# A change to a kernel

A Trainium2 kernel in raw Bass. Each change is traced through the code before it is run; then its result is given, and at the end why.

## The inputs

From the reference program:

~~~python
kernel_name = 'mk_decoder_postln_d1_seqx_r4_8e2ea2'
~~~

The reference program's inputs, by name, type and shape:

~~~text
x: float32 [32, 256, 256]
ctx_1024: float32 [32, 77, 256]
L0_attn_w_qkv: float32 [256, 768]
L0_attn_b_qkv: float32 [768]
L0_attn_w_proj: float32 [256, 256]
L0_attn_b_proj: float32 [256]
L0_xattn_w_q: float32 [256, 1024]
L0_xattn_w_k: float32 [256, 1024]
L0_xattn_w_v: float32 [256, 1024]
L0_xattn_w_o: float32 [1024, 256]
L0_ffn_k0: bool [512, 1024]
L0_ffn_k1: bool [1024, 1024]
L0_ffn_k2: bool [1024, 256]
L0_ffn_s0: float32 []
L0_ffn_s1: float32 []
L0_ffn_s2: float32 []
~~~

## The kernel

This version passes the check below. Parts that the changes do not touch are left out, as marked.

~~~python
from contextlib import ExitStack
import concourse.bass as bass
from concourse import mybir
F32 = mybir.dt.float32
F32R = mybir.dt.float32r
F16 = mybir.dt.float16
BF16 = mybir.dt.bfloat16
U8 = mybir.dt.uint8
ALU = mybir.AluOpType
ACT = mybir.ActivationFunctionType
AX_X = mybir.AxisListType.X
P = 128
MASKED = -1e30
LOWEST = -3e38
EPS = 1e-5
def nth(i, per, k):
    return i * per + k
def decoder_layer(nc, x, ctx, w_qkv, b_qkv, w_proj, b_proj, w_q, w_k, w_v, w_o, k0, k1, k2, s0, s1, s2, out):
    B, S, D = x.shape
    SK = ctx.shape[1]
    H = 16
    HD = D // H
    XD = w_q.shape[1] // H
    F = k1.shape[0]
    KD = D // P
    TB = S // P
    NP = H // 2
    KX = w_q.shape[1] // P
    KF = F // P
    R1_SCALE = 1.0 / 16
    SELF_SCALE = float(HD) ** -0.5
    CROSS_SCALE = float(XD) ** -0.5
    L0_BANK = (1, 0, 1, 0)
    L1_BANK = (1, 0, 1, 0)
    ROW_M = 3 * HD
    KST = ROW_M + 1
    NQ = D // HD // 2
    with ExitStack() as stack:
        def sb(name, shape, dt):
            return stack.enter_context(nc.sbuf_tensor(name, shape, dt))
        def sem(name):
            return stack.enter_context(nc.semaphore(name))
# ... lines 43 to 48 left out
        wk = sb("wk", [P, KD, H * XD], F32)
        wv = sb("wv", [P, KD, H * XD], F32)
# ... lines 51 to 75 left out
        q_st = sb("q_st", [P, NP, S], F32R)
# ... lines 77 to 87 left out
        ct = sb("ct", [P, KD, SK + 1], F32)
# ... lines 89 to 99 left out
        r0_h = sb("r0_h", [P, KF, S], F16)
        r0_l = sb("r0_l", [P, KF, S], F16)
# ... lines 102 to 116 left out
        ps = stack.enter_context(nc.psum_tensor("ps", [P, 8, 512], F32))
# ... lines 118 to 134 left out
        pe_xt, pe_qk, pe_v, pe_x2t, pe_ct, pe_k2, pe_v2 = (sem("pe_" + n) for n in "xt qk v x2t ct k2 v2".split())
        pe_sq, pe_mt, pe_st, pe_pv, pe_pj, pe_x1t = (sem("pe_" + n) for n in "sq mt st pv pj x1t".split())
        pe_q2, pe_sq2, pe_mt2, pe_st2, pe_pv2, pe_iv, pe_wo = (
            sem("pe_" + n) for n in "q2 sq2 mt2 st2 pv2 iv wo".split())
        pe_z0, pe_z1, pe_z2 = (sem("pe_" + n) for n in "z0 z1 z2".split())
        a_xt, a_qk, a_x2t, a_ct, a_k2, a_v2, a_nm, a_p, a_o, a_oh, a_x1t, a_q2, a_nm2, a_p2, a_o2, a_ih, a_o2h, a_r0, a_r1, a_y3 = (
            sem("a_" + n) for n in "xt qk x2t ct k2 v2 nm p o oh x1t q2 nm2 p2 o2 ih o2h r0 r1 y3".split())
        d_xt, d_qk, d_v, d_x2t, d_k2, d_mx, d_rc, d_on, d_ol, d_y1, d_x1, d_x1t, d_q2, d_mx2, d_is, d_il = (
            sem("d_" + n) for n in "xt qk v x2t k2 mx rc on ol y1 x1 x1t q2 mx2 is il".split())
        d_o2, d_o2l, d_y2, d_x2, d_r0, d_r1, d_y3, d_out = (
            sem("d_" + n) for n in "o2 o2l y2 x2 r0 r1 y3 out".split())
# ... lines 146 to 154 left out
        def column_pieces(n, stage, dst):
            if n:
                return [(stage, dst[:])]
            pieces = [(stage[:, :, 2 * D:], dst[:, :, 2 * D:])]
            for kk in range(KD):
                for m in range(2 * KD):
                    src = stage[:, kk, (m // 2) * D:(m // 2 + 1) * D].rearrange("p (n e d) -> p e d n", e=2, d=HD)
                    pieces.append((src[:, m % 2], dst[:, kk, m * P:(m + 1) * P].rearrange("p (d n) -> p d n", n=NP)))
            return pieces
        qk_d = nc.dram_tensor("qk_scratch", [2, P, 2 * KD, S], F32, kind="Internal").ap()
# ... lines 165 to 176 left out
        def _(sp):
# ... lines 178 to 181 left out
            for m in range(2 * KD):
                src = b_qkv[(m // 2) * D:(m // 2 + 1) * D].rearrange("(p e d) -> e d p", e=2, d=HD)[m % 2]
                sp.dma_start(bias_qk[:, m:m + 1], src, allow_slow_non_contiguous=True).then_inc(small_in, 16)
            for b in range(TB):
                sp.dma_start(bias_v[:, b, :], b_qkv[2 * D:3 * D].partition_broadcast(P)).then_inc(small_in, 16)
# ... lines 187 to 191 left out
            sp.dma_start(kb1, k1.rearrange("(k p) n -> p k n", p=P)).then_inc(kb_in, 16)
            sp.dma_start(wk[:], w_k.rearrange("(k p) n -> p k n", p=P)).then_inc(wkv_in, 16)
            sp.dma_start(wv[:], w_v.rearrange("(k p) n -> p k n", p=P)).then_inc(wkv_in, 16)
            sp.wait_ge(w_low, 2)
            sp.dma_start(stage_q, w_q.rearrange("(k p) n -> p k n", p=P)).then_inc(w_in[2], 16)
# ... lines 197 to 199 left out
            def load(j):
                sp.wait_ge(pe_xt, nth(j, 1, 0))
                sp.wait_ge(g_xb, nth(j, 1, 0))
                sp.wait_ge(pe_ct, nth(j, 1, 0))
                sp.dma_start(x_in[:], x_rows[bass.ds(j * S, S), :].rearrange("(b p) d -> p b d", p=P))\
                  .then_inc(x_loaded, 16)
                sp.dma_start(c_in[:], ctx_rows[bass.ds(j * SK, SK), :]).then_inc(c_loaded, 16)
# ... lines 207 to 219 left out
            def stack_max(j):
                sp.wait_ge(a_nm, nth(j, 1, 1))
                sp.wait_ge(q_stacked, nth(j, 64, 64))
                for e in range(2):
                    sp.dma_start(q_st[64 * e + ROW_M:64 * e + ROW_M + 1, :, :].bitcast(F32),
                                 neg_max[e::2, :].bitcast(F32)).then_inc(max_stacked, 16)
            def attention(i, g, more=True):
                if more:
                    load(i + 1)
                for m in range(KD):
                    sp.wait_ge(a_o, nth(i, 2, m + 1))
                    for part, dst in ((1, s_c), (0, o_c)):
                        for e in range(2):
                            sp.dma_start(dst[64 * e:64 * e + 64, m, :], o_raw[part::2, 2 * m + e, :])\
                              .then_inc(o_packed[m], 16)
                if g is not None:
                    store(g)
                if more:
                    head_stacks(i + 1)
                    stack_max(i + 1)
            def store(f):
                sp.wait_ge(d_out, nth(f, 2, 2))
                sp.dma_start(out_rows[bass.ds(f * S, S), :].rearrange("(b p) d -> p b d", p=P), y3[:])\
                  .then_inc(stored, 16)
            head_stacks(0)
            stack_max(0)
            attention(0, None)
            attention(1, None)
            with sp.Fori(2, B - 1) as i:
                attention(i, i - 2)
            attention(B - 1, B - 3, more=False)
            store(B - 2)
            store(B - 1)
            sp.wait_ge(stored, 16 * B)
        @block.gpsimd
        def _(pool):
# ... lines 256 to 269 left out
            pool.wait_ge(const_pool, 9)
            for g in range(4):
                pool.memset(sum_col[:, g, g:g + 1], 1.0).then_inc(const_pool, 1)
            pool.memset(sum_col[:, 0, 4:32], 1.0).then_inc(const_pool, 1)
            pool.wait_ge(const_pool, 14)
            pool.wait_ge(small_in, 16 * 11)
            def biased(j):
                pool.wait_ge(x_loaded, nth(j, 16, 16))
                pool.tensor_tensor(xb[:], x_in[:], bias_p[:], ALU.add).then_inc(g_xb, 1)
            def attention(i, g, more=True):
                for n in range(NP):
                    pool.wait_ge(a_p, nth(i, NP, n + 1))
                    pool.sem_inc(passed_pool, 1)
                    diag = pr[:, n % 2, :, 0:2 * P].rearrange("p a (b q) -> p a b q", b=2)
                    pool.affine_select(out=diag, in_=diag, compare_op=ALU.is_ge, fill=0.0, base=0,
                                       pattern=[[0, 2], [0, 2], [1, P]], channel_multiplier=-1).then_inc(g_p, 1)
                    if n == 5 and g is not None:
                        inverse_deviation(2, g)
                inverse_deviation(0, i)
                if more:
                    biased(i + 1)
                inverse_deviation(1, i)
            def inverse_deviation(n, i):
                pool.wait_ge(d_ag[n], nth(i, 2, 2))
                pool.sem_inc(passed_pool, 1)
                pool.tensor_scalar(var_eps[:, n, :], mv[:, n, :, 1], EPS, None, ALU.add).then_inc(g_ve[n], 1)
                pool.wait_ge(g_ve[n], nth(i, 1, 1))
                pool.tensor_tensor(rstd[:, n, :], var_eps[:, n, :], minus_half[:], ALU.pow).then_inc(g_rs[n], 1)
            biased(0)
            attention(0, None)
            attention(1, None)
            with pool.Fori(2, B - 1) as i:
                attention(i, i - 2)
            attention(B - 1, B - 3, more=False)
            inverse_deviation(2, B - 2)
            inverse_deviation(2, B - 1)
        @block.scalar
        def _(act):
            for n, (stage, high_part, _) in enumerate(split):
                act.wait_ge(w_in[n], 16)
                pieces = column_pieces(n, stage, high_part)
                for src, dst in pieces:
                    last = act.activation(dst, src, ACT.Copy)
                last.then_inc(w_high, 1)
            act.wait_ge(small_in, 16 * 11)
            def relu(bank, r_h, pe_z, done, f, u):
                act.wait_ge(pe_z, nth(f, 4, u + 1))
                act.activation(r_h[:, 2 * u:2 * u + 2, :], ps[:, bank, :], ACT.Relu).then_inc(done, 1)
            def transposed_x(j):
                act.wait_ge(pe_xt, nth(j, 1, 1))
                act.activation(xt_h[:], ps[:, 4, :], ACT.Copy).then_inc(a_xt, 1)
                act.wait_ge(pe_ct, nth(j, 1, 1))
                act.activation(ct[:, :, 0:SK], ps[:, 5, 0:2 * P].rearrange("p (k t) -> p k t", k=2)[:, :, 0:SK],
                               ACT.Copy).then_inc(a_ct, 1)
            def queries_keys(j, u):
                act.wait_ge(pe_qk, nth(j, 2, u + 1))
                for m in (2 * u, 2 * u + 1):
                    act.activation(qk_h[:, m, :], ps[:, 6 + u, (m % 2) * S:(m % 2 + 1) * S], ACT.Identity,
                                   bias=bias_qk[:, m:m + 1]).then_inc(a_qk, 1)
            def cross_keys(j, n):
                act.wait_ge(pe_k2, nth(j, 2, n + 1))
                src = ps[:, 4 + n, :].rearrange("p (m t) -> p m t", m=4)
                for e in range(2):
                    act.activation(kbd_h[64 * e:64 * e + 64, 4 * n:4 * n + 4, e, 0:SK],
                                   src[64 * e:64 * e + 64, :, 0:SK], ACT.Copy).then_inc(a_k2, 1)
            def negated_max(j):
                act.wait_ge(pe_mt, nth(j, 1, 1))
                act.activation(neg_max[:], ps[0:H, 4, 0:S], ACT.Copy, scale=-1.0).then_inc(a_nm, 1)
            def cross_values(j):
                for n in range(2):
                    act.wait_ge(pe_v2, nth(j, 2, n + 1))
                    act.activation(v2[:, n * 512:(n + 1) * 512], ps[0:SK, n, :], ACT.Copy).then_inc(a_v2, 1)
            def residual(f, first_f):
                act.wait_ge(d_x2, nth(f, 2, 2))
                if not first_f:
                    act.wait_ge(stored, nth(f, 16, 0))
                act.activation(y3[:], x2[:], ACT.Copy).then_inc(a_y3, 1)
            def attention(i, first, f, first_f=False, more=True):
                for n in range(NP):
                    act.wait_ge(pe_st, nth(i, NP, n + 1))
                    if n >= 2:
                        act.wait_ge(pe_pv, nth(i, NP, n - 1))
                    b = 4 + 2 * (n % 2)
                    act.activation(pr[:, n % 2, :, :], ps[:, b:b + 2, P:512], ACT.Exp, scale=SELF_SCALE)\
                       .then_inc(a_p, 1)
                    if n == 4 and not first:
                        transposed_x2(f)
                    if n == 6 and not first:
                        relu(L0_BANK[0], r0_h, pe_z0, a_r0, f, 0)
                    if n == NP - 1 and more:
                        transposed_x(i + 1)
                    if n in (4, NP - 1):
                        m = n // 6
                        act.wait_ge(pe_pv, nth(i, NP, 4 * m + 4))
                        act.activation(o_raw[:, 2 * m:2 * m + 2, :], ps[:, 2 + m, :], ACT.Copy).then_inc(a_o, 1)
                if not first:
                    relu(L0_BANK[1], r0_h, pe_z0, a_r0, f, 1)
                act.wait_ge(d_on, nth(i, 2, 1))
                act.activation(o_h[:, 0, :], o_c[:, 0, :], ACT.Copy).then_inc(a_oh, 1)
                if not first:
                    relu(L0_BANK[2], r0_h, pe_z0, a_r0, f, 2)
                if more:
                    queries_keys(i + 1, 0)
                if not first:
                    relu(L0_BANK[3], r0_h, pe_z0, a_r0, f, 3)
                if more:
                    queries_keys(i + 1, 1)
                act.wait_ge(d_on, nth(i, 2, 2))
                act.activation(o_h[:, 1, :], o_c[:, 1, :], ACT.Copy).then_inc(a_oh, 1)
                if not first:
                    residual(f, first_f)
                    relu(L1_BANK[0], r1_h, pe_z1, a_r1, f, 0)
# ... lines 382 to 384 left out
                for u in range(4):
                    act.wait_ge(pe_q2, nth(i, 4, u + 1))
                    act.activation(q2_h[:, 2 * u:2 * u + 2, :], ps[:, 6 + u % 2, :], ACT.Copy).then_inc(a_q2, 1)
                    if u >= 2 and not first:
                        relu(L1_BANK[u], r1_h, pe_z1, a_r1, f, u)
                act.wait_ge(pe_mt2, nth(i, 1, 1))
# ... lines 391 to 393 left out
                for u in range(5):
                    if u < 4:
                        for e in range(2):
                            act.wait_ge(pe_st2, nth(i, 8, 2 * u + e + 1))
                            if u >= 2:
                                act.wait_ge(pe_pv2, nth(i, 4, u - 1))
                            act.activation(probs[0:SK, 2 * (u % 2) + e, :], ps[0:SK, 4 + 2 * (u % 2) + e, :],
                                           ACT.Exp, scale=CROSS_SCALE).then_inc(a_p2, 1)
                    if u >= 1:
                        act.wait_ge(pe_pv2, nth(i, 4, u))
                        act.activation(o2[:, 2 * u - 2:2 * u, :], ps[:, 2, :], ACT.Copy).then_inc(a_o2, 1)
                if more:
                    cross_keys(i + 1, 0)
                act.wait_ge(d_is, nth(i, 1, 1))
                act.activation(inv_h[:], inv_s, ACT.Copy).then_inc(a_ih, 1)
# ... lines 409 to 418 left out
            def transposed_x2(f):
                act.wait_ge(pe_x2t, nth(f, 1, 1))
                act.activation(x2t_h[:], ps[:, 0, :], ACT.Copy).then_inc(a_x2t, 1)
# ... lines 422 to 440 left out
        def _(dve):
# ... lines 442 to 459 left out
            def split_low(n):
                stage, high_part, low_part = split[n]
                dve.wait_ge(w_high, n + 1)
                for (src, dst), (_, top) in zip(column_pieces(n, stage, low_part), column_pieces(n, stage, high_part)):
                    last = dve.tensor_tensor(dst, src, top.bitcast(F32), ALU.subtract)
                last.then_inc(w_low, 1)
# ... lines 466 to 478 left out
            def layer_norm_stats(n, y, i):
                for b in range(TB):
                    dve.bn_stats(stats[:, n, b, :], y[:, b, :]).then_inc(d_bn[n], 1)
                for b in range(TB):
                    dve.wait_ge(d_bn[n], nth(i, 2, b + 1))
                    dve.sem_inc(passed_dve, 1)
                    dve.bn_aggr(mv[:, n, b, :], stats[:, n, b, :]).then_inc(d_ag[n], 1)
            def layer_norm_apply(n, dst, y, done, i):
                dve.wait_ge(g_rs[n], nth(i, 1, 1))
                for b in range(TB):
                    dve.tensor_scalar(dst[:, b, :], y[:, b, :], mv[:, n, b, 0:1], rstd[:, n, b:b + 1],
                                      ALU.subtract, ALU.mult).then_inc(done, 1)
            def relu_low(bank, r_h, r_l, high_done, done, f, u):
                dve.wait_ge(high_done, nth(f, 4, u + 1))
                dve.scalar_tensor_tensor(r_l[:, 2 * u:2 * u + 2, :], ps[:, bank, :].rearrange("p (a t) -> p a t", a=2),
                                         0.0, r_h[:, 2 * u:2 * u + 2, :], ALU.max, ALU.subtract).then_inc(done, 1)
            def self_max(i, h):
                dve.wait_ge(pe_sq, nth(i, H, h + 1))
                bank = h % 2
                for b, keys in enumerate((slice(0, P), slice(S, 2 * S))):
                    k = 2 * h + b
                    width = (b + 1) * P
                    if not (isinstance(i, int) and i == 0 and k < 4):
                        dve.wait_ge(d_mx, nth(i, 2 * H, k - 3))
                    dve.sem_inc(passed_dve, 1)
                    dve.tensor_tensor_reduce(out=junk[:, h % 2, b * P:b * P + width], in0=ps[:, bank, keys],
                                             in1=causal[:, b * P:b * P + width], scale=1.0, scalar=LOWEST,
                                             op0=ALU.add, op1=ALU.max, accum_out=row_max[:, b, h:h + 1])\
                       .then_inc(d_mx, 1)
            def transposed_x(j):
                dve.wait_ge(a_xt, nth(j, 1, 1))
                dve.tensor_tensor(xt_l[:].rearrange("p a b -> p (a b)"), ps[:, 4, :],
                                  xt_h[:].rearrange("p a b -> p (a b)").bitcast(F32), ALU.subtract).then_inc(d_xt, 1)
            def queries_keys(j, m):
                dve.wait_ge(a_qk, nth(j, 4, 2 * (m // 2) + 2))
                dve.scalar_tensor_tensor(qk_l[:, m, :], ps[:, 6 + m // 2, (m % 2) * S:(m % 2 + 1) * S],
                                         bias_qk[:, m:m + 1], qk_h[:, m, :].bitcast(F32),
                                         ALU.add, ALU.subtract).then_inc(d_qk, 1)
            def self_values(j):
                dve.wait_ge(pe_v, nth(j, 1, 1))
                dve.tensor_tensor(v[:, :, :, 0::2].rearrange("p b h d -> p (b h) d"),
                                  ps[:, 5, :].rearrange("p (m d) -> p m d", d=HD),
                                  bias_v[:].rearrange("p b (h d) -> p (b h) d", d=HD), ALU.add).then_inc(d_v, 1)
            def self_output(i, m):
                dve.wait_ge(o_packed[m], nth(i, 64, 64))
                dve.reciprocal(s_c[:, m, :], s_c[:, m, :]).then_inc(d_rc, 1)
                dve.wait_ge(d_rc, nth(i, 2, m + 1))
                dve.tensor_tensor(o_c[:, m, :], o_c[:, m, :], s_c[:, m, :], ALU.mult).then_inc(d_on, 1)
            def self_output_low(i, m):
                dve.wait_ge(a_oh, nth(i, 2, m + 1))
                dve.tensor_tensor(o_l[:, m, :], o_c[:, m, :], o_h[:, m, :].bitcast(F32), ALU.subtract).then_inc(d_ol, 1)
            def cross_keys(j, n):
                for e in range(2):
                    dve.wait_ge(a_k2, nth(j, 4, 2 * n + e + 1))
                    rows = slice(64 * e, 64 * e + 64)
                    dve.tensor_tensor(k2_l[rows, 4 * n:4 * n + 4, 0:SK],
                                      ps[:, 4 + n, :].rearrange("p (m t) -> p m t", m=4)[rows, :, 0:SK],
                                      kbd_h[rows, 4 * n:4 * n + 4, e, 0:SK].bitcast(F32), ALU.subtract)\
                       .then_inc(d_k2, 1)
            def attention(i, first, f, g, more=True):
                if not first:
                    layer_norm_apply(1, x2, x2, d_x2, f)
                if g is not None:
                    ffn_sum(g)
                if not first:
                    transposed_x2(f)
                if g is not None:
                    ffn_norm(g)
                if not first:
                    relu_low(L0_BANK[0], r0_h, r0_l, a_r0, d_r0, f, 0)
                if more:
                    transposed_x(i + 1)
                self_output(i, 0)
                self_output_low(i, 0)
                if not first:
                    for u in range(1, 4):
                        relu_low(L0_BANK[u], r0_h, r0_l, a_r0, d_r0, f, u)
                if more:
                    queries_keys(i + 1, 0)
                    queries_keys(i + 1, 1)
                self_output(i, 1)
                self_output_low(i, 1)
                if more:
                    queries_keys(i + 1, 2)
                    queries_keys(i + 1, 3)
# ... lines 564 to 568 left out
                layer_norm_stats(0, x1, i)
                if not first:
                    relu_low(L1_BANK[0], r1_h, r1_l, a_r1, d_r1, f, 0)
                layer_norm_apply(0, x1, x1, d_x1, i)
                if not first:
                    relu_low(L1_BANK[1], r1_h, r1_l, a_r1, d_r1, f, 1)
                dve.wait_ge(a_x1t, nth(i, 1, 1))
                dve.tensor_tensor(xt_l[:].rearrange("p a b -> p (a b)"), ps[:, 3, :],
                                  xt_h[:].rearrange("p a b -> p (a b)").bitcast(F32), ALU.subtract).then_inc(d_x1t, 1)
                for u in range(5):
# ... lines 579 to 583 left out
                    if u >= 1:
                        for t in (2 * u - 2, 2 * u - 1):
                            dve.wait_ge(pe_sq2, nth(i, KX, t + 1))
                            at = 64 * (t % 2) + t // 2
                            dve.tensor_reduce(row_max2[:, :, at:at + 33:32],
                                              ps[:, 4 + t % 2, :].rearrange("p (b e k) -> p b e k", b=2, e=2)[:, :, :, 0:SK],
                                              AX_X, ALU.max).then_inc(d_mx2, 1)
                    if u >= 3 and not first:
                        relu_low(L1_BANK[u - 1], r1_h, r1_l, a_r1, d_r1, f, u - 1)
                if more:
                    for h in range(H):
                        self_max(i + 1, h)
                dve.wait_ge(pe_pv2, nth(i, 4, 4))
                dve.reciprocal(inv_s, ps[:, 3, 0:S]).then_inc(d_is, 1)
                dve.wait_ge(a_ih, nth(i, 1, 1))
# ... lines 599 to 617 left out
            def transposed_x2(f):
                dve.wait_ge(a_x2t, nth(f, 1, 1))
                dve.tensor_tensor(x2t_l[:].rearrange("p a b -> p (a b)"), ps[:, 0, :],
                                  x2t_h[:].rearrange("p a b -> p (a b)"), ALU.subtract).then_inc(d_x2t, 1)
            def ffn_sum(f):
                dve.wait_ge(a_y3, nth(f, 1, 1))
                for b in range(TB):
                    dve.wait_ge(pe_z2, nth(f, 2, b + 1))
                    dve.scalar_tensor_tensor(y3[:, b, :], ps[:, b, 0:D], ffn_coef[:, 3:4], y3[:, b, :],
                                             ALU.mult, ALU.add).then_inc(d_y3, 1)
                dve.wait_ge(d_y3, nth(f, 2, 2))
                layer_norm_stats(2, y3, f)
            def ffn_norm(f):
                layer_norm_apply(2, y3, y3, d_out, f)
# ... lines 632 to 655 left out
        def _(pe):
# ... lines 657 to 660 left out
            pe.wait_ge(w_bin, 4)
            def transposes(src, bank, i, done):
                for kk in range(KD):
                    for b in range(TB):
                        last = pe.transpose(ps[:, bank, kk * S + b * P:kk * S + (b + 1) * P],
                                            src[:, b, kk * P:(kk + 1) * P], ident[:])
                last.then_inc(done, 1)
            def weights_by_tokens(dst, w_h, w_l, cols, a_h, a_l, low_ready=None):
                for n, (w, a) in enumerate(((w_h, a_h), (w_l, a_h), (w_h, a_l))):
                    if n == 2 and low_ready:
                        pe.wait_ge(*low_ready)
                    for kk in range(KD):
                        last = pe.matmul(dst, w[:, kk, cols], a[:, kk, :], start=kk == 0 and n == 0,
                                         stop=kk == KD - 1 and n == 2)
                return last
            def tokens_by_weights(dst, a_h, a_l, b, w_h, w_l, cols):
                rows = slice(b * P, (b + 1) * P)
                for n, (a, w) in enumerate(((a_h, w_h), (a_h, w_l), (a_l, w_h))):
                    for kk in range(KD):
                        last = pe.matmul(dst, a[:, kk, rows], w[:, kk, cols], start=kk == 0 and n == 0,
                                         stop=kk == KD - 1 and n == 2)
                return last
            def layer0(f, m):
                u = m // 2
                if m == 0:
                    pe.wait_ge(a_x2t, nth(f, 1, 1))
                if m >= 4 and m % 2 == 0:
                    pe.wait_ge(d_r0, nth(f, 4, u - 1))
                for half, x2t in enumerate((x2t_h, x2t_l)):
                    if m == 0 and half == 1:
                        pe.wait_ge(d_x2t, nth(f, 1, 1))
                    for kk in range(KD):
                        last = pe.matmul(ps[:, L0_BANK[u], (m % 2) * S:(m % 2 + 1) * S], w0[:, kk, m * P:(m + 1) * P],
                                         x2t[:, kk, :], start=half == 0 and kk == 0, stop=half == 1 and kk == KD - 1)
                if m % 2:
                    last.then_inc(pe_z0, 1)
            def layer1(f, q):
                m, part = q // 4, q % 4
                u = m // 2
                if q < 4:
                    pe.wait_ge(d_r0, nth(f, 4, max(q + 1, 3)))
                if q == 8:
                    pe.wait_ge(d_r0, nth(f, 4, 4))
                if q % 8 == 0 and u >= 2:
                    pe.wait_ge(d_r1, nth(f, 4, u - 1))
                for kk in (2 * part, 2 * part + 1):
                    dst = ps[:, L1_BANK[u], (m % 2) * S:(m % 2 + 1) * S]
                    pe.matmul(dst, w1[:, kk, m * P:(m + 1) * P], r0_h[:, kk, :], start=kk == 0, stop=False)
                    last = pe.matmul(dst, w1[:, kk, m * P:(m + 1) * P], r0_l[:, kk, :], start=False, stop=kk == KF - 1)
                if q % 8 == 7:
                    last.then_inc(pe_z1, 1)
            def layer2(f, b, blocks=range(KF)):
                if b == 0 and blocks[0] == 0:
                    pe.wait_ge(d_r1, nth(f, 4, 4))
                rows = slice(b * P, (b + 1) * P)
                for kk in blocks:
                    pe.matmul(ps[:, b, 0:D], r1_h[:, kk, rows], w2[:, kk, :], start=kk == 0, stop=False)
                    last = pe.matmul(ps[:, b, 0:D], r1_l[:, kk, rows], w2[:, kk, :], start=False, stop=kk == KF - 1)
                if kk == KF - 1:
                    last.then_inc(pe_z2, 1)
            def transposed_x2(f):
                pe.wait_ge(d_x2, nth(f, 2, 2))
                transposes(x2, 0, f, pe_x2t)
            def scores_by_query(i, h):
                if h >= 2:
                    pe.wait_ge(d_mx, nth(i, 2 * H, 2 * (h - 1)))
                rows = slice(64 * (h % 2), 64 * (h % 2) + ROW_M)
                for b in range(TB):
                    last = pe.matmul(ps[:, h % 2, b * S:(b + 1) * S], q_st[rows, h // 2, b * P:(b + 1) * P],
                                     k_st[rows, h // 2, :], start=True, stop=True)
                last.then_inc(pe_sq, 1)
            def scores_by_key(i, n):
                if n >= 2:
                    pe.wait_ge(a_p, nth(i, NP, n - 1))
                for e in range(2):
                    rows = slice(64 * e, 64 * e + KST)
                    for kb in (1, 0):
                        last = pe.matmul(ps[:, 4 + 2 * (n % 2) + e, (1 - kb) * S:(2 - kb) * S],
                                         k_st[rows, n, kb * P:(kb + 1) * P], q_st[rows, n, :], start=True, stop=True)
                last.then_inc(pe_st, 1)
            def values(i, n):
                pe.wait_ge(g_p, nth(i, NP, n + 1))
                for e in range(2):
                    h = 2 * n + e
                    g, j = h // 4, h % 4
                    c = (g % 2) * S
                    rows = slice(32 * j, 32 * j + 32)
                    pe.matmul(ps[rows, 2 + g // 2, c:c + S], v[:, 0, h, :], pr[:, n % 2, e, P:3 * P],
                              start=True, stop=False)
                    last = pe.matmul(ps[rows, 2 + g // 2, c + P:c + S], v[:, 1, h, :], pr[:, n % 2, e, 0:P],
                                     start=False, stop=True)
                last.then_inc(pe_pv, 1)
            def cross_scores_by_query(i, t):
                if t >= 2:
                    pe.wait_ge(d_mx2, nth(i, KX, t - 1))
                for b in range(TB):
                    last = pe.matmul(ps[:, 4 + t % 2, b * S:(b + 1) * S], q2_h[:, t, b * P:(b + 1) * P],
                                     kbd_h[:, t, :, :].rearrange("p e k -> p (e k)"), start=True, stop=True)
                last.then_inc(pe_sq2, 1)
            def cross_scores_by_key(i, u, between):
                if u >= 2:
                    pe.wait_ge(a_p2, nth(i, 8, 2 * u - 2))
                for e in range(2):
                    rows = slice(64 * e, 64 * e + 64)
                    for t in (2 * u, 2 * u + 1):
                        dst = ps[0:SK, 4 + 2 * (u % 2) + e, (t % 2) * S:(t % 2 + 1) * S]
                        pe.matmul(dst, kbd_h[:, t, e, 0:SK], q2_h[:, t, :], start=True, stop=False)
                        pe.matmul(dst, kbd_h[:, t, e, 0:SK], q2_l[:, t, :], start=False, stop=False)
                        pe.matmul(dst, k2_l[rows, t, 0:SK], q2_h[rows, t, :], start=False, stop=False)
                        last = pe.matmul(dst, head_row[:, t // 2, 2 * (t % 2) + e, 0:SK], neg_max2[:],
                                         start=False, stop=True)
                        if t % 2:
                            last.then_inc(pe_st2, 1)
                        between(4 * u + 2 * e + t % 2)
            def cross_values(i, u):
                pe.wait_ge(a_p2, nth(i, 8, 2 * u + 2))
                if u >= 1:
                    pe.wait_ge(a_o2, nth(i, 4, u))
                for t in (2 * u, 2 * u + 1):
                    for e in range(2):
                        p = probs[0:SK, 2 * (u % 2) + e, (t % 2) * S:(t % 2 + 1) * S]
                        pe.matmul(ps[64 * e:64 * e + 64, 2, (t % 2) * S:(t % 2 + 1) * S],
                                  v2[:, (2 * t + e) * XD:(2 * t + e + 1) * XD], p, start=True, stop=True)
                for t in (2 * u, 2 * u + 1):
                    for e in range(2):
                        p = probs[0:SK, 2 * (u % 2) + e, (t % 2) * S:(t % 2 + 1) * S]
                        j = (2 * t + e) % 4
                        last = pe.matmul(ps[32 * j:32 * j + 32, 3, 0:S], sum_col[:, u, :], p,
                                         start=u == 0, stop=u == 3)
                last.then_inc(pe_pv2, 1)
            def transposed_inputs(j):
                pe.wait_ge(x_loaded, nth(j, 16, 16))
                transposes(x_in, 4, j, pe_xt)
                pe.wait_ge(c_loaded, nth(j, 16, 16))
                for kk in range(KD):
                    last = pe.transpose(ps[:, 5, kk * P:kk * P + SK], c_in[:, kk * P:(kk + 1) * P],
                                        ident[0:SK, 0:SK])
                last.then_inc(pe_ct, 1)
            def queries_keys(j, u):
                for m in (2 * u, 2 * u + 1):
                    last = weights_by_tokens(ps[:, 6 + m // 2, (m % 2) * S:(m % 2 + 1) * S], wqkv_h, wqkv_l,
                                             slice(m * P, (m + 1) * P), xt_h, xt_l)
                    if m % 2:
                        last.then_inc(pe_qk, 1)
            def self_values(j):
                for b in range(TB):
                    last = tokens_by_weights(ps[:, 5, b * D:(b + 1) * D], xt_h, xt_l, b, wqkv_h, wqkv_l,
                                             slice(2 * D, 3 * D))
                last.then_inc(pe_v, 1)
            def spread_inverse(i, u):
                if u >= 2:
                    pe.wait_ge(d_o2, nth(i, 4, u - 1))
                for t in (2 * u, 2 * u + 1):
                    dst = ps[:, 2 + u % 2, (t % 2) * S:(t % 2 + 1) * S]
                    seam = (2 * t + 1) * (SK + 1)
                    pair = head_row[:].rearrange("p u j k -> p (u j k)")[:, seam - XD:seam + XD]
                    pe.matmul(dst, pair, inv_h[:], start=True, stop=False)
                    last = pe.matmul(dst, pair, inv_l[:], start=False, stop=True)
                last.then_inc(pe_iv, 1)
            def cross_keys(j, n):
                if n == 0:
                    pe.wait_ge(a_ct, nth(j, 1, 1))
                for m in range(4 * n, 4 * n + 4):
                    for kk in range(KD):
                        last = pe.matmul(ps[:, 4 + m // 4, (m % 4) * P:(m % 4) * P + SK], wk[:, kk, m * P:(m + 1) * P],
                                         ct[:, kk, 0:SK], start=kk == 0, stop=kk == KD - 1)
                    if m % 4 == 3:
                        last.then_inc(pe_k2, 1)
            def cross_values_of(j, n):
                for kk in range(KD):
                    last = pe.matmul(ps[0:SK, n, :], ct[:, kk, 0:SK], wv[:, kk, n * 512:(n + 1) * 512],
                                     start=kk == 0, stop=kk == KD - 1)
                last.then_inc(pe_v2, 1)
            def transposed_max(j):
                pe.wait_ge(d_k2, nth(j, 4, 2))
                for b in range(TB):
                    last = pe.transpose(ps[0:H, 4, b * P:(b + 1) * P], row_max[:, b, :], ident[:])
                last.then_inc(pe_mt, 1)
            def layer1_until(f, q0, q1):
                if f is not None:
                    for q in range(q0, q1):
                        layer1(f, q)
            Z_PJ, Z_LN, Z_XT = 6, 17, 20
            Z_Q2 = (20, 21, 24, 26, 29)
            def attention(i, f, g, more=True):
                pe.wait_ge(max_stacked, nth(i, 32, 32))
                pe.wait_ge(a_nm, nth(i, 1, 1))
                pe.wait_ge(d_k2, nth(i, 4, 4))
                pe.wait_ge(a_v2, nth(i, 2, 2))
                for n in range(NP + 1):
                    if n == 1 and f is not None:
                        pe.wait_ge(d_y2, nth(f, 1, 1))
                    if n < NP:
                        scores_by_key(i, n)
                    if n < 4 and g is not None:
                        layer2(g, n // 2, range(4 * (n % 2), 4 * (n % 2) + 4))
                    if n == 4 and f is not None:
                        if g is not None:
                            pe.wait_ge(d_y3, nth(g, 2, 1))
                        transposed_x2(f)
                        if g is not None:
                            pe.wait_ge(d_y3, nth(g, 2, 2))
                    if n >= 5 and f is not None:
                        layer0(f, n - 5)
                    if n == NP and more:
                        pe.wait_ge(a_p, nth(i, NP, NP - 1))
                        transposed_inputs(i + 1)
                    if n >= 1:
                        values(i, n - 1)
                if f is not None:
                    layer0(f, 4)
                    layer0(f, 5)
                if more:
                    pe.wait_ge(a_xt, nth(i + 1, 1, 1))
                    pe.wait_ge(d_xt, nth(i + 1, 1, 1))
                    queries_keys(i + 1, 0)
                if f is not None:
                    layer0(f, 6)
                    layer0(f, 7)
                if more:
                    queries_keys(i + 1, 1)
                    pe.wait_ge(a_ct, nth(i + 1, 1, 1))
                    self_values(i + 1)
                layer1_until(f, 0, Z_PJ)
                pe.wait_ge(a_oh, nth(i, 2, 2))
                pe.wait_ge(d_ol, nth(i, 2, 2))
                for b in range(TB):
                    last = tokens_by_weights(ps[:, 4, b * D:(b + 1) * D], o_h, o_l, b, wp_h, wp_l, slice(0, D))
                last.then_inc(pe_pj, 1)
                layer1_until(f, Z_PJ, Z_LN)
                pe.wait_ge(d_x1, nth(i, 2, 2))
                transposes(x1, 3, i, pe_x1t)
                layer1_until(f, Z_LN, Z_XT)
                pe.wait_ge(a_x1t, nth(i, 1, 1))
                if more:
                    pe.wait_ge(d_qk, nth(i + 1, 4, 4))
                    pe.wait_ge(d_v, nth(i + 1, 1, 1))
                for u in range(5):
# ... lines 899 to 902 left out
                            last = weights_by_tokens(ps[:, 6 + u % 2, (t % 2) * S:(t % 2 + 1) * S], wq_h, wq_l,
                                                     slice(t * P, (t + 1) * P), xt_h, xt_l,
                                                     (d_x1t, nth(i, 1, 1)) if t == 0 else None)
                        last.then_inc(pe_q2, 1)
                    if u >= 1:
                        layer1_until(f, Z_Q2[u - 1], Z_Q2[u])
                        pe.wait_ge(a_q2, nth(i, 4, u))
                        cross_scores_by_query(i, 2 * u - 2)
                        cross_scores_by_query(i, 2 * u - 1)
                layer1_until(f, Z_Q2[4], 4 * KF)
                pe.wait_ge(d_mx2, nth(i, KX, KX))
                for b in range(TB):
                    last = pe.transpose(ps[:, 2, b * P:(b + 1) * P], row_max2[:, b, :], ident[:])
                last.then_inc(pe_mt2, 1)
                pe.wait_ge(d_q2, nth(i, 4, 4))
                pe.wait_ge(a_nm2, nth(i, 1, 1))
                if f is not None:
                    pe.wait_ge(d_r1, nth(f, 4, 4))
                if more:
                    pe.wait_ge(q_stacked, nth(i + 1, 64, 64))
                    pe.wait_ge(k_stacked, nth(i + 1, 64, 64))
                def between(h):
                    if more:
                        scores_by_query(i + 1, h)
                for u in range(5):
                    if u < 4:
                        cross_scores_by_key(i, u, between)
                    if u == 4 and more:
                        cross_keys(i + 1, 0)
                    if u >= 1:
                        cross_values(i, u - 1)
                if more:
                    cross_keys(i + 1, 1)
                    pe.wait_ge(d_mx, nth(i + 1, 2 * H, 2 * H))
                    cross_values_of(i + 1, 0)
                pe.wait_ge(a_ih, nth(i, 1, 1))
                pe.wait_ge(d_il, nth(i, 1, 1))
                pe.wait_ge(a_o2, nth(i, 4, 4))
                spread_inverse(i, 0)
                spread_inverse(i, 1)
                if more:
                    cross_values_of(i + 1, 1)
                spread_inverse(i, 2)
                spread_inverse(i, 3)
                if more:
                    transposed_max(i + 1)
                for t in range(KX):
                    if t % 2 == 0:
                        pe.wait_ge(a_o2h, nth(i, 4, t // 2 + 1))
                    for n, (a, w) in enumerate(((high, wo_h), (high, wo_l), (low, wo_h))):
                        if t % 2 == 0 and n == 2:
                            pe.wait_ge(d_o2l, nth(i, 4, t // 2 + 1))
                        for b in range(TB):
                            last = pe.matmul(ps[:, 6 + b, 0:D], a[:, t, b * P:(b + 1) * P], w[:, t, :],
                                             start=t == 0 and n == 0, stop=t == KX - 1 and n == 2)
                last.then_inc(pe_wo, 1)
            transposed_inputs(0)
            pe.wait_ge(a_xt, 1)
            pe.wait_ge(d_xt, 1)
            queries_keys(0, 0)
            queries_keys(0, 1)
            pe.wait_ge(a_ct, 1)
            self_values(0)
            pe.wait_ge(d_v, 1)
            cross_keys(0, 0)
            cross_keys(0, 1)
            pe.wait_ge(q_stacked, 64)
            pe.wait_ge(k_stacked, 64)
            for h in range(H):
                scores_by_query(0, h)
            pe.wait_ge(d_mx, 2 * H)
            transposed_max(0)
            cross_values_of(0, 0)
            cross_values_of(0, 1)
            attention(0, None, None)
            attention(1, 0, None)
            with pe.Fori(2, B - 1) as i:
                attention(i, i - 1, i - 2)
            attention(B - 1, B - 2, B - 3, more=False)
            for b in range(TB):
                layer2(B - 2, b)
            pe.wait_ge(d_y3, nth(B - 2, 2, 1))
            transposed_x2(B - 1)
            pe.wait_ge(d_y3, nth(B - 2, 2, 2))
            for m in range(KF):
                layer0(B - 1, m)
            layer1_until(B - 1, 0, 4 * KF)
            for b in range(TB):
                layer2(B - 1, b)
_INS = ["x", "ctx_1024", "L0_attn_w_qkv", "L0_attn_b_qkv", "L0_attn_w_proj", "L0_attn_b_proj", "L0_xattn_w_q",
        "L0_xattn_w_k", "L0_xattn_w_v", "L0_xattn_w_o", "L0_ffn_k0", "L0_ffn_k1", "L0_ffn_k2", "L0_ffn_s0",
        "L0_ffn_s1", "L0_ffn_s2"]
def kernel(**inputs):
# ... lines 996 to 998 left out
    from concourse.bass_utils import run_bass_kernel_spmd as _run
    nc = _bacc.Bacc("TRN2", target_bir_lowering=False, num_devices=1)
    arrays, args = {}, []
    for name in _INS:
        a = _np.ascontiguousarray(inputs[name])
        arrays[f"in_{name}"] = a
        args.append(nc.dram_tensor(f"in_{name}", a.shape, _mybir.dt.from_np(a.dtype), kind="ExternalInput").ap())
    shape = tuple(inputs["x"].shape)
    args.append(nc.dram_tensor("out_0", shape, _mybir.dt.float32, kind="ExternalOutput").ap())
# ... lines 1008 to 1011 left out
~~~

## The check

Each version is built for the chip and then run in the instruction-level simulator with its race detector on. The run must end, and the outputs must be finite and agree with the reference within bounds. A version can fail by a data race, a semaphore race, a deadlock, NaN or inf, wrong values, a read of memory that it has not written, or a refusal by the build. The simulator fills memory that was never written with NaN and refuses most reads of bytes that still belong to an earlier tile.

## Change 1, to the kernel above

~~~diff
--- before.py
+++ after.py
@@ -276,19 +276,20 @@
             def biased(j):
                 pool.wait_ge(x_loaded, nth(j, 16, 16))
                 pool.tensor_tensor(xb[:], x_in[:], bias_p[:], ALU.add).then_inc(g_xb, 1)
-            def attention(i, g, more=True):
+            def attention(i, f, g, more=True):
                 for n in range(NP):
                     pool.wait_ge(a_p, nth(i, NP, n + 1))
                     pool.sem_inc(passed_pool, 1)
                     diag = pr[:, n % 2, :, 0:2 * P].rearrange("p a (b q) -> p a b q", b=2)
                     pool.affine_select(out=diag, in_=diag, compare_op=ALU.is_ge, fill=0.0, base=0,
                                        pattern=[[0, 2], [0, 2], [1, P]], channel_multiplier=-1).then_inc(g_p, 1)
-                    if n == 5 and g is not None:
+                    if n == 0 and f is not None:
+                        inverse_deviation(1, f)
+                    if n == 6 and g is not None:
                         inverse_deviation(2, g)
                 inverse_deviation(0, i)
                 if more:
                     biased(i + 1)
-                inverse_deviation(1, i)
             def inverse_deviation(n, i):
                 pool.wait_ge(d_ag[n], nth(i, 2, 2))
                 pool.sem_inc(passed_pool, 1)
@@ -296,11 +297,12 @@
                 pool.wait_ge(g_ve[n], nth(i, 1, 1))
                 pool.tensor_tensor(rstd[:, n, :], var_eps[:, n, :], minus_half[:], ALU.pow).then_inc(g_rs[n], 1)
             biased(0)
-            attention(0, None)
-            attention(1, None)
+            attention(0, None, None)
+            attention(1, 0, None)
             with pool.Fori(2, B - 1) as i:
-                attention(i, i - 2)
-            attention(B - 1, B - 3, more=False)
+                attention(i, i - 1, i - 2)
+            attention(B - 1, B - 2, B - 3, more=False)
+            inverse_deviation(1, B - 1)
             inverse_deviation(2, B - 2)
             inverse_deviation(2, B - 1)
         @block.scalar
@@ -358,8 +360,8 @@
                         relu(L0_BANK[0], r0_h, pe_z0, a_r0, f, 0)
                     if n == NP - 1 and more:
                         transposed_x(i + 1)
-                    if n in (4, NP - 1):
-                        m = n // 6
+                    if n in (5, NP - 1):
+                        m = n // (NP - 1)
                         act.wait_ge(pe_pv, nth(i, NP, 4 * m + 4))
                         act.activation(o_raw[:, 2 * m:2 * m + 2, :], ps[:, 2 + m, :], ACT.Copy).then_inc(a_o, 1)
                 if not first:
@@ -494,7 +496,7 @@
                                          0.0, r_h[:, 2 * u:2 * u + 2, :], ALU.max, ALU.subtract).then_inc(done, 1)
             def self_max(i, h):
                 dve.wait_ge(pe_sq, nth(i, H, h + 1))
-                bank = h % 2
+                bank = 1 - h % 2
                 for b, keys in enumerate((slice(0, P), slice(S, 2 * S))):
                     k = 2 * h + b
                     width = (b + 1) * P
@@ -548,10 +550,12 @@
                     relu_low(L0_BANK[0], r0_h, r0_l, a_r0, d_r0, f, 0)
                 if more:
                     transposed_x(i + 1)
+                if not first:
+                    relu_low(L0_BANK[1], r0_h, r0_l, a_r0, d_r0, f, 1)
                 self_output(i, 0)
                 self_output_low(i, 0)
                 if not first:
-                    for u in range(1, 4):
+                    for u in (2, 3):
                         relu_low(L0_BANK[u], r0_h, r0_l, a_r0, d_r0, f, u)
                 if more:
                     queries_keys(i + 1, 0)
@@ -726,7 +730,7 @@
                     pe.wait_ge(d_mx, nth(i, 2 * H, 2 * (h - 1)))
                 rows = slice(64 * (h % 2), 64 * (h % 2) + ROW_M)
                 for b in range(TB):
-                    last = pe.matmul(ps[:, h % 2, b * S:(b + 1) * S], q_st[rows, h // 2, b * P:(b + 1) * P],
+                    last = pe.matmul(ps[:, 1 - h % 2, b * S:(b + 1) * S], q_st[rows, h // 2, b * P:(b + 1) * P],
                                      k_st[rows, h // 2, :], start=True, stop=True)
                 last.then_inc(pe_sq, 1)
             def scores_by_key(i, n):
@@ -771,8 +775,9 @@
                                          start=False, stop=True)
                         if t % 2:
                             last.then_inc(pe_st2, 1)
-                        between(4 * u + 2 * e + t % 2)
-            def cross_values(i, u):
+                        if u == 0 or (e, t % 2) != (1, 1):
+                            between()
+            def cross_values(i, u, between):
                 pe.wait_ge(a_p2, nth(i, 8, 2 * u + 2))
                 if u >= 1:
                     pe.wait_ge(a_o2, nth(i, 4, u))
@@ -781,13 +786,16 @@
                         p = probs[0:SK, 2 * (u % 2) + e, (t % 2) * S:(t % 2 + 1) * S]
                         pe.matmul(ps[64 * e:64 * e + 64, 2, (t % 2) * S:(t % 2 + 1) * S],
                                   v2[:, (2 * t + e) * XD:(2 * t + e + 1) * XD], p, start=True, stop=True)
+                        between()
                 for t in (2 * u, 2 * u + 1):
                     for e in range(2):
                         p = probs[0:SK, 2 * (u % 2) + e, (t % 2) * S:(t % 2 + 1) * S]
                         j = (2 * t + e) % 4
                         last = pe.matmul(ps[32 * j:32 * j + 32, 3, 0:S], sum_col[:, u, :], p,
                                          start=u == 0, stop=u == 3)
-                last.then_inc(pe_pv2, 1)
+                        if (t % 2, e) == (1, 1):
+                            last.then_inc(pe_pv2, 1)
+                        between()
             def transposed_inputs(j):
                 pe.wait_ge(x_loaded, nth(j, 16, 16))
                 transposes(x_in, 4, j, pe_xt)
@@ -817,20 +825,19 @@
                     pe.matmul(dst, pair, inv_h[:], start=True, stop=False)
                     last = pe.matmul(dst, pair, inv_l[:], start=False, stop=True)
                 last.then_inc(pe_iv, 1)
-            def cross_keys(j, n):
-                if n == 0:
+            def cross_keys(j, n, step):
+                if n == 0 and step == 0:
                     pe.wait_ge(a_ct, nth(j, 1, 1))
-                for m in range(4 * n, 4 * n + 4):
-                    for kk in range(KD):
-                        last = pe.matmul(ps[:, 4 + m // 4, (m % 4) * P:(m % 4) * P + SK], wk[:, kk, m * P:(m + 1) * P],
-                                         ct[:, kk, 0:SK], start=kk == 0, stop=kk == KD - 1)
-                    if m % 4 == 3:
-                        last.then_inc(pe_k2, 1)
-            def cross_values_of(j, n):
-                for kk in range(KD):
-                    last = pe.matmul(ps[0:SK, n, :], ct[:, kk, 0:SK], wv[:, kk, n * 512:(n + 1) * 512],
-                                     start=kk == 0, stop=kk == KD - 1)
-                last.then_inc(pe_v2, 1)
+                m, kk = 4 * n + step // 2, step % 2
+                last = pe.matmul(ps[:, 4 + n, (m % 4) * P:(m % 4) * P + SK], wk[:, kk, m * P:(m + 1) * P],
+                                 ct[:, kk, 0:SK], start=kk == 0, stop=kk == KD - 1)
+                if step == 7:
+                    last.then_inc(pe_k2, 1)
+            def cross_values_of(j, n, kk):
+                last = pe.matmul(ps[0:SK, n, :], ct[:, kk, 0:SK], wv[:, kk, n * 512:(n + 1) * 512],
+                                 start=kk == 0, stop=kk == KD - 1)
+                if kk == KD - 1:
+                    last.then_inc(pe_v2, 1)
             def transposed_max(j):
                 pe.wait_ge(d_k2, nth(j, 4, 2))
                 for b in range(TB):
@@ -841,7 +848,8 @@
                     for q in range(q0, q1):
                         layer1(f, q)
             Z_PJ, Z_LN, Z_XT = 6, 17, 20
-            Z_Q2 = (20, 21, 24, 26, 29)
+            Z_Q2 = (20, 21, 24, 26, 28)
+            Z_MT = 29
             def attention(i, f, g, more=True):
                 pe.wait_ge(max_stacked, nth(i, 32, 32))
                 pe.wait_ge(a_nm, nth(i, 1, 1))
@@ -909,39 +917,45 @@
                         pe.wait_ge(a_q2, nth(i, 4, u))
                         cross_scores_by_query(i, 2 * u - 2)
                         cross_scores_by_query(i, 2 * u - 1)
-                layer1_until(f, Z_Q2[4], 4 * KF)
+                layer1_until(f, Z_Q2[4], Z_MT)
                 pe.wait_ge(d_mx2, nth(i, KX, KX))
                 for b in range(TB):
                     last = pe.transpose(ps[:, 2, b * P:(b + 1) * P], row_max2[:, b, :], ident[:])
                 last.then_inc(pe_mt2, 1)
+                layer1_until(f, Z_MT, 4 * KF)
                 pe.wait_ge(d_q2, nth(i, 4, 4))
                 pe.wait_ge(a_nm2, nth(i, 1, 1))
-                if f is not None:
-                    pe.wait_ge(d_r1, nth(f, 4, 4))
                 if more:
                     pe.wait_ge(q_stacked, nth(i + 1, 64, 64))
                     pe.wait_ge(k_stacked, nth(i + 1, 64, 64))
-                def between(h):
+                heads = iter(range(H))
+                def between():
+                    h = next(heads)
+                    if h < 2 and f is not None:
+                        pe.wait_ge(d_r1, nth(f, 4, 3 + h))
                     if more:
                         scores_by_query(i + 1, h)
                 for u in range(5):
                     if u < 4:
                         cross_scores_by_key(i, u, between)
-                    if u == 4 and more:
-                        cross_keys(i + 1, 0)
-                    if u >= 1:
-                        cross_values(i, u - 1)
-                if more:
-                    cross_keys(i + 1, 1)
+                    if u in (1, 2):
+                        steps = iter(range(8))
+                        cross_values(i, u - 1, lambda: between() if next(steps) == 3 else None)
+                    if u in (3, 4):
+                        steps = iter(range(8))
+                        cross_values(i, u - 1, lambda: cross_keys(i + 1, u - 3, next(steps)) if more else None)
+                if more:
                     pe.wait_ge(d_mx, nth(i + 1, 2 * H, 2 * H))
-                    cross_values_of(i + 1, 0)
+                    cross_values_of(i + 1, 0, 0)
+                    cross_values_of(i + 1, 0, 1)
+                    cross_values_of(i + 1, 1, 0)
                 pe.wait_ge(a_ih, nth(i, 1, 1))
                 pe.wait_ge(d_il, nth(i, 1, 1))
                 pe.wait_ge(a_o2, nth(i, 4, 4))
                 spread_inverse(i, 0)
                 spread_inverse(i, 1)
                 if more:
-                    cross_values_of(i + 1, 1)
+                    cross_values_of(i + 1, 1, 1)
                 spread_inverse(i, 2)
                 spread_inverse(i, 3)
                 if more:
@@ -964,16 +978,17 @@
             pe.wait_ge(a_ct, 1)
             self_values(0)
             pe.wait_ge(d_v, 1)
-            cross_keys(0, 0)
-            cross_keys(0, 1)
+            for step in range(16):
+                cross_keys(0, step // 8, step % 8)
             pe.wait_ge(q_stacked, 64)
             pe.wait_ge(k_stacked, 64)
             for h in range(H):
                 scores_by_query(0, h)
             pe.wait_ge(d_mx, 2 * H)
             transposed_max(0)
-            cross_values_of(0, 0)
-            cross_values_of(0, 1)
+            for n in range(2):
+                for kk in range(KD):
+                    cross_values_of(0, n, kk)
             attention(0, None, None)
             attention(1, 0, None)
             with pe.Fori(2, B - 1) as i:
~~~

### Trace

1. The diff, hunk by hunk.
   - Pool `attention(i, f, g)`: `inverse_deviation(1, ·)` moves from the end of item i to n == 0 of item i+1. `inverse_deviation(2, g)` moves from n == 5 to n == 6. Calls are adapted, and one `inverse_deviation(1, B - 1)` is added (d_ag, g_ve, g_rs).
   - ACT: the first `o_raw` copy moves from n = 4 to n = 5, with `m = n // (NP - 1)` (bank 2 or 3, a_o).
   - DVE `self_max`: bank becomes `1 - h % 2`.
   - DVE attention: `relu_low` u = 1 goes ahead of `self_output(i, 0)`.
   - PE `scores_by_query`: bank becomes `1 - h % 2`.
   - PE `cross_scores_by_key` and `cross_values`: the `between` calls are redistributed.
   - PE `cross_keys` and `cross_values_of`: cut into single matmul steps (banks 4, 5, 0, 1; pe_k2, pe_v2).
   - PE: `Z_Q2` ends at 28 and `Z_MT` = 29 is new, so layer1 quarters 29 to 31 follow the `row_max2` transposes. The d_r1 wait moves into `between`, which now takes its head from `iter(range(H))`.
   - PE prologue: adapted loops.

2. Pool. Can `inverse_deviation(1, f)` at n == 0 form a cycle? At item 1 it follows the wait a_p >= 9. That exp needs pe_st from `scores_by_key(1, 0)`, which PE issues at n = 0, ahead of `pe.wait_ge(d_y2, ...)` at n == 1. DVE's `layer_norm_apply(1, x2, x2, d_x2, f)` opens its item 1 and waits for g_rs[1] >= 1, which Pool then gives. The statistics call for n = 1 is in left-out lines. On the printed lines no cycle arises. The counts stay one per item: items 0 to B-2 inside attention, B-1 after it.

3. `inverse_deviation(2, g)` at n == 6 needs a_p 7. ACT's exp 6 needs pe_st 7 and pe_pv 5. PE reaches those through `values(4)` (g_p 5) and `scores_by_key(6)` (a_p 5). `layer0(f, 0)` at PE n = 5 needs d_x2t, which DVE emits in `transposed_x2(f)` before `ffn_norm(g)`. DVE blocking in `ffn_norm` therefore does not hold back exp 6, and the move is harmless.

4. ACT n in (5, 7): 5 // 7 = 0 and 7 // 7 = 1, so m is 0, then 1, with waits pe_pv 4 and 8 of the item. `values` for heads 0 to 7 uses bank 2 and for heads 8 to 15 bank 3 (`2 + g // 2`). The copy of bank 2 at n = 5 meets `values` writing bank 3 only. The SP side still waits for a_o 1 and 2 in order.

5. `relu_low` u = 1 now precedes `self_output(i, 0)` and waits for a_r0 2. ACT's relu 1 comes before its d_on wait, and needs pe_z0 2 from `layer0(f, 3)` at PE n = 8. Layer0 m = 3 needs nothing from `self_output`. That is closed.

6. Bank swap. Does the split d_r1 wait fit it? `L1_BANK` is (1, 0, 1, 0): unit 2 sits in bank 1 and unit 3 in bank 0. Head 0 now writes bank 1 after `nth(f, 4, 3)`, so unit 2 has been read. Head 1 writes bank 0 after `nth(f, 4, 4)`. `self_max` reads the same swapped bank, and the reuse wait d_mx 2(h-1) covers head h-2, of equal parity. This is consistent.

7. Layer1 quarters 29 to 31 after the transposes: ACT's relu 3 waits for pe_z1 4, now given after pe_mt2. The transposes need d_mx2 8. DVE emits that at u = 4 from t = 6, 7, before its `relu_low` of unit 3 in the same trip. Those reductions need pe_sq2 8, hence a_q2 4, which ACT emits at u = 3 ahead of its relu 3. No wait points back, so there is no cycle.

8. Cross keys inside `cross_values`. Bank 4 at `cross_values(i, 2)`: that call first waits for a_p2 of 2·2+2 = 6, so exps of u = 0 to 2 are finished and banks 4 and 5 have been read. The u = 3 scores use banks 6 and 7. `kbd_h` is rewritten by ACT's `cross_keys` only after its exps for u = 3, whose pe_st2 follows the matmuls that read it. `pe_k2` at step 7 comes once per n. The eight steps per call match the eight `between()` calls (four in each loop), and the lambda's `u` is used in its own trip. `cross_values_of(i + 1, 1, 0)` writes bank 1 after d_mx 2H, when all `self_max` reads have ended.

9. How many heads does `between` issue per item? Before, it ran 16 times: 4 units by 2 e by 2 t. Now the call is under `if u == 0 or (e, t % 2) != (1, 1):`.
   - u = 0: (0,0), (0,1), (1,0), (1,1), which is 4 calls, heads 0 to 3.
   - u = 1: three calls, heads 4 to 6. Then `cross_values(i, 0, ...)` with `if next(steps) == 3` makes one, head 7.
   - u = 2: three calls, heads 8 to 10. Then `cross_values(i, 1, ...)` makes one, head 11.
   - u = 3: three calls, heads 12 to 14. `cross_values(i, 2, ...)` passes a lambda that calls `cross_keys`, not `between`.
   - u = 4: `cross_values(i, 3, ...)` also calls `cross_keys`.
   The total is 4 + 4 + 4 + 3 = 15. Head 15 is never issued.

10. Could anything else issue head 15? `scores_by_query` appears in `between` and in the prologue, and the prologue is for item 0 only. `heads` is simply left with one value; no exception arises at build.

11. Consequence in `attention(0, None, None)`, more = True. The prologue gave pe_sq 16 and d_mx 32. Item 1 adds 15 to pe_sq, making 31. DVE runs `for h in range(H): self_max(i + 1, h)`. At h = 15 it waits for `nth(1, 16, 16)` = 32 and stays there with d_mx at 32 + 30 = 62. PE then meets `pe.wait_ge(d_mx, nth(i + 1, 2 * H, 2 * H))` = 64 and stays as well. PE's later instructions are behind that wait, so nothing raises pe_sq again. DVE's `reciprocal` for d_is also sits behind the stuck head, so ACT stops at d_is too.

12. Is there an earlier failure? The prologue swaps banks consistently, and its 16 `cross_keys` steps and two `cross_values_of` pairs match the old matmuls, with pe_k2 and pe_v2 rising by 2 each. Nothing in steps 2 to 8 produced an unordered access. The left-out parts of attention cannot supply a pe_sq increment through the printed `between`.

13. Weighing: the missing sixteenth head is certain on every schedule and strikes in item 0, before any output is stored. The forecast is a hang: DVE waiting on pe_sq 32 and PE waiting on d_mx 64.

Verdict before the run: it deadlocks (chance of passing: 3 in 100).

### Result

The version deadlocked.

~~~text
DeadlockException: Deadlock detected!
simulate(): machine quiescent with 29 timeline(s) still parked — deadlock:
  core 0 I-123: parked on SemWait { wait: SyncWait { sync_type: semaphore, id: 150, ant_name: Some("a_nm"), wait_mode: sem_ge_imm, wait_value: Some(2), wait_reg: None }, receive_overhead_ns: 0 }
  core 0 I-1428: parked on SemWait { wait: SyncWait { sync_type: semaphore, id: 128, ant_name: Some("pe_sq"), wait_mode: sem_ge_imm, wait_value: Some(32), wait_reg: None }, receive_overhead_ns: 11 }
  core 0 I-2860: parked on SemWait { wait: SyncWait { sync_type: semaphore, id: 169, ant_name: Some("d_mx"), wait_mode: sem_ge_imm, wait_value: Some(64), wait_reg: None }, receive_overhead_ns: 29 }
  core 0 I-322: parked on SemWait { wait: SyncWait { sync_type: semaphore, id: 151, ant_name: Some("a_p"), wait_mode: sem_ge_imm, wait_value: Some(9), wait_reg: None }, receive_overhead_ns: 8 }
  core 0 I-625: parked on SemWait { wait: SyncWait { sync_type: semaphore, id: 178, ant_name: Some("d_is"), wait_mode: sem_ge_imm, wait_value: Some(1), wait_reg: None }, receive_overhead_ns: 8 }
[cut]
~~~

## Trying a fix

Steps 9 and 11 found it: 15 heads leave `pe_sq` at 31, so I-1428 waits for 32 and I-2860 for `d_mx` 64. The shown `d_is`, `a_nm` and `a_p` waits follow; the list is cut. Unit 3 needs its fourth call, since its `cross_values` issues key steps.

~~~diff
--- before.py
+++ after.py
@@ -776,5 +776,5 @@
                         if t % 2:
                             last.then_inc(pe_st2, 1)
-                        if u == 0 or (e, t % 2) != (1, 1):
+                        if u in (0, 3) or (e, t % 2) != (1, 1):
                             between()
             def cross_values(i, u, between):
~~~

The calls become 4 + (3 + 1) + (3 + 1) + 4 = 16, so `pe_sq` reaches 32 and `d_mx` can reach 64. Head 15 writes bank 0 after the wait on `d_mx` that covers head 13, and follows the `pe_st2` increment. With `more=False` the iterator also yields exactly 16 values. The remaining risk is an ordering fault in the moved Pool or layer1 work, or in left-out lines, that the hang hid. Chance of passing: 88 in 100.

The patched version passed the check.

The run ends without a deadlock or a race report, which confirms the missing head; the patched version was not run on a chip. The patch cures the fault, and the only wait it adds is the one on `d_mx` that `scores_by_query` makes for each head from 2 on. It gives up one part of the thinning: unit 3 of `cross_scores_by_key` again issues four heads instead of three. The code shows another place, a `between()` call at one step of `cross_values(i, 2, ...)`, beside `cross_keys`; no run tried it.

## Why change 1 failed

The rule comes from the code: a wait needs as many increments as it counts. Before the change, `between(4 * u + 2 * e + t % 2)` computed the head from the loop indices, so every head was issued once by construction. A chip would hang as well, since nothing raises the semaphore again; the Trainium skill's page on debugging hangs names unsatisfiable semaphore waits as a cause. Chip: not run.

The trace in hindsight. The forecast of the trace was right. Steps 9 and 11 decided it, and both hold. Step 2 left the statistics call for n = 1 open, as its lines are left out. The patched version settles that doubt for the simulator: it differs from the failing one in one condition only, so the moved `inverse_deviation` calls, the swapped banks and the late layer1 quarters cause no failure there.

To carry over. When calls that draw heads from an iterator are spread over several loops under conditions, count the calls trip by trip and compare the total with the semaphore count that the consumer waits for; an iterator with values left over raises no error.
